# A change to a kernel

A Trainium2 kernel in raw Bass. Each change is traced through the code before it is run; then its result is given, and at the end why.

## The kernel

This version passes the check below. Parts that the changes do not touch are left out, as marked.

~~~python
import concourse.bass as bass
from concourse import mybir
from contextlib import ExitStack
def build(nc, x, pairs, weight_rows, edges, tails, mats_dram, rows_dram, bias_rows, cols, w_edge, out, N, E, F, FE):
    mats = list(mats_dram)
    fp32, bf16, fp16, i32 = mybir.dt.float32, mybir.dt.bfloat16, mybir.dt.float16, mybir.dt.int32
    ALU, ACT, AX = mybir.AluOpType, mybir.ActivationFunctionType, mybir.AxisListType
    P, U = 128, 8
    GE = P * U
    NG = -(-E // GE)
    NG += -NG % 4
    NT = NG * U
    FT, RT = E // P, E % P
    NPAD_E = NG * GE - E
# ... lines 15 to 20 left out
    AW = NP + P
    MAXK = -(-N // P) + 1
    WIN, WIN_MUL, WIN_SHIFT = 80, 205, 14
    assert all((x * WIN_MUL >> WIN_SHIFT) >= x // WIN for x in range(N + P)) and (WIN - 1) * WIN_MUL >> WIN_SHIFT == 0
# ... lines 25 to 47 left out
    with ctx:
        def sb(name, shape, dt=fp32):
            return ctx.enter_context(nc.sbuf_tensor(name, shape, dt))
        def pb(name, shape, dt=fp32):
            return ctx.enter_context(nc.psum_tensor(name, shape, dt))
        def sem(name):
            return ctx.enter_context(nc.semaphore(name))
# ... lines 55 to 57 left out
        UH, PARTS = U // 2, 6
        KE = PARTS * UH * FE
        UF4 = UH * FE
        ECH = P // UF4
        EGC = NG // ECH
        EPIECE = ((0, EGC - EGC // 2), (EGC - EGC // 2, EGC // 2))
        ECOLS, E_PARTS = EGC * 2 * P, (0, 1, 2, 0, 1, 0)
        assert P % UF4 == 0 and NG % ECH == 0 and len(E_PARTS) == PARTS and ECOLS == NT * FE
        eaT_dram = nc.dram_tensor("eaT_dram", (ECH, KE, ECOLS), bf16, kind="Internal").ap()
        keys_dram = nc.dram_tensor("keys_dram", (P, NTW), fp32, kind="Internal").ap()
        slos_dram = nc.dram_tensor("slos_dram", (P, NTW), fp16, kind="Internal").ap()
        blocks_dram = nc.dram_tensor("blocks_dram", (NBLK, P, NB * P), bf16, kind="Internal").ap()
        parts_dram = nc.dram_tensor("parts_dram", (NP, 3 * F), bf16, kind="Internal").ap()
        idx_all = sb("idx_all", [P, NG, U], i32)
        dstrel = sb("dstrel", [P, NG, U])
        X = sb("X", [P, NB, F])
        TAB = sb("TAB", [P, NB, F])
        aggX = sb("aggX", [F + 1, AW])
        aggT = aggX[0:F, :]
        spare = sb("spare", [P, NP])
# ... lines 78 to 87 stand in the diff
        identb = sb("identb", [P, P], bf16)
        iota0 = sb("iota0", [P, P])
        iotak = sb("iotak", [P, P])
        ones_row = sb("ones_row", [1, P])
        ones_bf = sb("ones_bf", [P, F + 1], bf16)
        eps_col = sb("eps_col", [P, 1])
        one_col = sb("one_col", [P, 1])
        base_row = sb("base_row", [1, NG])
# ... lines 96 to 122 left out
        ARENA = 82272 // 4
# ... lines 124 to 137 left out
        EA_END = NG * 2 * KE * 2
# ... lines 139 to 150 left out
        late = Carve(key_at, first.at)
        assert 2 * CB * F * 4 + CB * P * 4 + CB * F * 2 <= first.at - key_at - (NT - GT) * 2 - 32
        l_rows_sb = first(3 * F, bf16)
        R1 = first(F)
        tt3 = [late(CB * F).rearrange("p (b f) -> p b f", f=F) for i in range(2)]
        xT = late(CB * P)
        sq_junk = late(CB * F, bf16).rearrange("p (b f) -> p b f", f=F)
        second = Carve(0, 4 * ARENA)
# ... lines 159 to 165 stand in the diff
        rows = [second(U * F).rearrange("p (u f) -> p u f", f=F) for i in range(4)]
        oh = [second(U * P).rearrange("p (u n) -> p u n", n=P) for i in range(2)]
        big, big2, big3 = second(GE), second(GE), second(GE)
        qwin = [second(3 * F, bf16) for i in range(2)]
        rows += [r.rearrange("p (u f) -> p u f", f=F) for r in (second(U * F), work[0][:, 0:U * F])]
        third = Carve(0, 4 * ARENA)
        wadj = third(NB * PB).rearrange("p (b n) -> p b n", n=PB)
        assert third.at >= EA_END
# ... lines 174 to 177 left out
        er_out = third(GE)
# ... lines 179 to 187 left out
        dst_room = in_tab(GE // 2)
        dst_w, er_sq = dst_room[:, 0:NWG * U].bitcast(i32), dst_room.bitcast(bf16)
        ea_ring = [in_tab(n * P).bitcast(bf16)[0:KE, :].rearrange("p (g h e) -> p g h e", h=2, e=P) for _, n in EPIECE]
# ... lines 191 to 204 left out
        assert t_at + GE // 2 <= NP - NB * F and KW <= 2 * P
        ps01 = pb("ps01", [P, 8, P])
        ps23 = pb("ps23", [P, 8, P])
# ... lines 208 to 211 left out
        psA = [ps01, ps23]
        def mat(name):
            return M[0:F, mats.index(name), :]
        def bias(name):
            return brow[0:1, bias_rows.index(name), :]
        def cvec(name):
            return col[:, cols.index(name):cols.index(name) + 1]
        def flat(ap):
            return ap.rearrange("p a b -> p (a b)")
# ... lines 221 to 230 left out
        s_pad, s_dst, s_src, s_ea, s_w, s_const = sem("s_pad"), sem("s_dst"), sem("s_src"), sem("s_ea"), sem("s_w"), sem("s_const")
# ... lines 232 to 235 left out
        ea_rest = tabf[:, NT:NT + ECOLS]
        FULL_H, LAST_T = FT // UH, FT % UH
        assert FULL_H + 1 == NG * 2 and 0 < LAST_T < UH
        EA_LOADS, EA_STORES = ECH + 2, ECH * PARTS
# ... lines 240 to 253 left out
        wf, wm, wpart = [spare[0:KE, NT * FE + i * UH * F:NT * FE + (i + 1) * UH * F].rearrange("p (u f) -> p u f", f=F) for i in range(3)]
        assert NT * FE + 3 * UH * F <= NB * F
        tmin, tmax, cover = small[:, 28:29], small[:, 29:30], small[:, 30:32]
        ok, k_f, s_f, top, far, top_w, w_f = [small[0:1, 33 + i:34 + i] for i in range(7)]
        rowsel = small[0:KE, 40:43]
        BIAS_ROW = {"L0W1": "L0b1", "L0W2": "L0b2", "L2WaT": "L2b"}
# ... lines 260 to 262 left out
        windows_ps = [(ps01, ps67[:, 0:4, :]), (ps45, ps67[:, 4:8, :])]
        cover_ps, ok_ps = ps23[0:1, 1, 0:1], ps23[:, 2, 0:1]
# ... lines 265 to 280 left out
        with nc.Block() as block:
            @block.vector
            def _(eng):
# ... lines 284 to 289 left out
                def edge_weights(link):
                    eng.wait_ge(s_w, 16 * (2 + len(mats) + len(BIAS_ROW) + len(cols) + PARTS * UH))
                    eng.wait_ge(s_sel, 6)
                    link(nc.vector.tensor_copy(w6[:, :, :], wf))
                    link(nc.vector.tensor_tensor(wm, wf, w6[:, :, :], ALU.subtract))
                    link(nc.vector.tensor_scalar(wpart, w6[:, :, :], rowsel[:, 0:1], None, ALU.mult))
                    link(nc.vector.tensor_copy(w6[:, :, :], wm))
                    link(nc.vector.tensor_tensor(wf, wm, w6[:, :, :], ALU.subtract))
                    link(nc.vector.scalar_tensor_tensor(out=wpart, in0=w6[:, :, :], scalar=rowsel[:, 1:2], in1=wpart, op0=ALU.mult, op1=ALU.add))
                    link(nc.vector.tensor_copy(w6[:, :, :], wf))
# ... lines 300 to 305 stand in the diff
                eng.wait_ge(s_first, 16)
                link(nc.vector.tensor_copy(first_f, first_i))
                step["first"] = link.n
# ... lines 309 to 315 stand in the diff
                link(nc.vector.tensor_reduce(gmin, dstrel[:, :, :], AX.X, ALU.min))
                link(nc.vector.scalar_tensor_tensor(out=f_far, in0=dstf, scalar=FAR, in1=dstf, op0=ALU.is_lt, op1=ALU.mult))
                link(nc.vector.tensor_reduce(gmax, f_far.rearrange("p (g u) -> p g u", u=U), AX.X, ALU.max))
                step["groups"] = link.n
                eng.wait_ge(s_pe, 1)
                link(nc.vector.tensor_reduce(tmin[0:NG, :], ps01[0:NG, 0, :], AX.X, ALU.min))
                link(nc.vector.tensor_reduce(tmax[0:NG, :], ps01[0:NG, 4, :], AX.X, ALU.max))
                link(nc.vector.tensor_copy(spread_in[0:NG, 0, :], tmin[0:NG, :].to_broadcast([NG, P])))
                link(nc.vector.tensor_copy(spread_in[0:NG, 1, :], tmax[0:NG, :].to_broadcast([NG, P])))
# ... lines 325 to 331 left out
                link(nc.vector.tensor_copy(grpB, ps23[:, 0, 0:NG]))
# ... lines 333 to 344 left out
                link(nc.vector.tensor_tensor(base_run[0:1, :], ps23[0:1, 4, 0:NG], base_row[0:1, :], ALU.subtract))
                link(nc.vector.tensor_reduce(top, ps23[0:1, 4, 0:GFIRST], AX.X, ALU.max))
                link(nc.vector.tensor_reduce(top_w, ps23[0:1, 4, 0:WFIRST], AX.X, ALU.max))
# ... lines 348 to 358 left out
                link(nc.vector.tensor_scalar(far, far, float(WIN), None, ALU.is_lt))
# ... lines 360 to 404 left out
                    wlink(nc.vector.tensor_scalar(to, got_ps, miss_col[:, 0:1], None, ALU.add))
                for to, got_ps in turned_windows(windows_ps[1], src_w):
                    wlink(nc.vector.tensor_copy(to, got_ps))
                wlink(nc.vector.tensor_scalar(flat(grel), flat(grel), miss_col[:, 0:1], None, ALU.add))
                wlink.done()
            @block.gpsimd
            def _(eng):
                eng.memset(dst_i[:, FT:NT], int(FAR)).then_inc(s_pad, 1)
                eng.memset(flat(idx_all[:, :, :])[:, FT:NT], 0).then_inc(s_pad, 1)
                eng.memset(X[:, NB - 1:NB, :], 0.0).then_inc(s_pad, 1)
                eng.memset(wf, 0.0).then_inc(s_pad, 1)
                eng.memset(ident[:, :], 0.0).then_inc(s_const, 1)
                eng.memset(rowsel, 1.0).then_inc(s_const, 1)
                eng.iota(iota_i, pattern=[[1, P]], base=0, channel_multiplier=0).then_inc(s_const, 1)
                eng.iota(key_i, pattern=[[1, KWE]], base=0, channel_multiplier=0).then_inc(s_const, 1)
                eng.iota(bound_i, pattern=[[NVT * WN, NV]], base=0, channel_multiplier=WN).then_inc(s_const, 1)
                eng.wait_ge(s_const, 5)
                eng.affine_select(out=ident[:, :], in_=ident[:, :], compare_op=ALU.not_equal, fill=1.0,
                                  base=0, pattern=[[-1, P]], channel_multiplier=1).then_inc(s_const, 1)
                eng.memset(one_col[:, :], 1.0).then_inc(s_const, 1)
                eng.memset(lastinc[:, :], 0.0).then_inc(s_mask, 1)
                eng.memset(ones_row[:, :], 1.0).then_inc(s_mask, 1)
# ... lines 427 to 430 left out
                CU = UH * FE
# ... lines 432 to 443 left out
                            out=runs_i[0:NVT, v * 2 * P:(v + 1) * 2 * P], out_offset=None, in_=pairs[:, :],
                            in_offset=bass.IndirectOffsetOnAxis(ap=start_i[0:NVT, v:v + 1], axis=0)).then_inc(s_fetch[h], 16)
                for h in range(2):
                    fetch_runs(h, step["tile"])
                for h in range(2):
                    eng.wait_ge(s_fetch[h], 16 * HV)
                    fetch_runs(h, step["start", h])
            @block.sync
# ... lines 452 to 458 stand in the diff
                    eng.dma_start(spare[c * UF4:(c + 1) * UF4, 0:wide], edges["ea"][:, at:at + wide]).then_inc(s_ea, 16)
                eng.dma_start(spare[P - UF4:P - UF4 + LAST_T * FE, ECOLS - P:ECOLS], edges["ea_last"]).then_inc(s_ea, 16)
                eng.dma_start(spare[P - UF4 + LAST_T * FE:P - UF4 + (LAST_T + 1) * FE, ECOLS - P:ECOLS - P + RT], tails["ea"]).then_inc(s_ea, 16)
                eng.dma_start(flat(idx_all[:, :, :])[:, 0:FT], edges["src"]).then_inc(s_src, 16)
                eng.dma_start(flat(idx_all[:, :, :])[0:RT, FT:FT + 1], tails["src"].rearrange("(p u) -> p u", u=1)).then_inc(s_src, 16)
                for i, name in enumerate(bias_rows):
                    eng.dma_start(brow[0:1, i, :], rows_dram[name].rearrange("(a f) -> a f", a=1)).then_inc(s_bias, 16)
                eng.dma_start(X[:, 0:NB - 1, :], x[0:(NB - 1) * P, :].rearrange("(b p) f -> p b f", p=P)).then_inc(s_w, 16)
                eng.dma_start(X[0:N - (NB - 1) * P, NB - 1, :], x[(NB - 1) * P:N, :]).then_inc(s_w, 16)
                for i, name in enumerate(mats):
                    eng.dma_start(M[0:F, i, :], mats_dram[name]).then_inc(s_w, 16)
                for name, b in BIAS_ROW.items():
                    eng.dma_start(M[F:F + 1, mats.index(name), :], rows_dram[b].rearrange("(a f) -> a f", a=1)).then_inc(s_w, 16)
                for i, name in enumerate(cols):
                    eng.dma_start(col[:, i:i + 1], rows_dram[name].rearrange("(f a) -> f a", a=1)).then_inc(s_w, 16)
                for c in range(PARTS):
                    for u in range(UH):
                        o = (c * UH + u) * FE
                        eng.dma_start(wf[o:o + FE, u, :], w_edge).then_inc(s_w, 16)
                eng.wait_ge(s_w, 16 * (2 + len(mats) + len(BIAS_ROW) + len(cols) + PARTS * UH))
                eng.wait_ge(s_src, 32)
                for part in range(3):
                    eng.wait_ge(s_act, part + 1)
                    for row in range(PARTS):
                        if E_PARTS[row] == part:
                            for c in range(ECH):
                                eng.dma_start(eaT_dram[c, row * UF4:(row + 1) * UF4, :], ea_part[part][c * UF4:(c + 1) * UF4, :]).then_inc(s_ea6, 16)
            @block.tensor
            def _(eng):
                eng.wait_ge(s_const, 7)
                eng.wait_ge(s_dve, step["groups"])
                nc.tensor.transpose(ps01[0:NG, 0, :], gmin, ident[:, :])
                nc.tensor.transpose(ps01[0:NG, 4, :], gmax, ident[:, :]).then_inc(s_pe, 1)
                eng.wait_ge(s_dve, step["spread"])
                nc.tensor.matmul(ps23[:, 0, 0:NG], spread_in[0:NG, 0, :], ident[0:NG, 0:NG], start=True, stop=True)
                nc.tensor.matmul(ps23[:, 4, 0:NG], spread_in[0:NG, 1, :], ident[0:NG, 0:NG], start=True, stop=True).then_inc(s_pe, 1)
# ... lines 495 to 509 left out
                    last = nc.tensor.matmul(cover_ps, cover[0:NVT, h:h + 1], one_col[0:NVT, :], start=h == 0, stop=h == 1)
                last.then_inc(s_pe, 1)
                eng.wait_ge(s_dve, step["ok"])
                nc.tensor.matmul(ok_ps, ones_row[0:1, :], ok, start=True, stop=True).then_inc(s_pe, 1)
            @block.scalar
            def _(eng):
                eng.wait_ge(s_dve, step["first"])
                for v in range(NV):
                    if v:
# ... lines 519 to 525 stand in the diff
                        eng.wait_ge(s_less, after)
                    nc.scalar.activation(ea_part[part], source, ACT.Copy).then_inc(s_act, 1)
                eng.wait_ge(s_pe, 3)
                nc.scalar.activation(flat(bias_all[:, :, :]), flat(ps45[:, 0:4, :])[:, 0:5 * F], ACT.Copy).then_inc(s_bias, 1)
                eng.wait_ge(s_bias, 16 * len(bias_rows) + 1)
        def passes(eng):
            return eng.value_load(kcnt[0:1, 0:1], min_val=1, max_val=MAXW)
        def strays(eng):
            return eng.value_load(scnt[0:1, 0:1], min_val=1, max_val=MAXK * NT)
# ... lines 535 to 540 left out
        def end_pass(link):
            link(nc.vector.tensor_scalar(base_run[0:1, :], base_run[0:1, :], float(WIN), None, ALU.add))
            link(nc.vector.tensor_scalar(iotak[:, :], iotak[:, :], float(WIN), None, ALU.add))
# ... lines 544 to 548 left out
        def accumulate(eng, target, g, ps):
            at = eng.value_load(basek_i[0:1, bass.ds(g, 1)], min_val=0, max_val=NP)
            return lambda: nc.vector.tensor_tensor(target[:, bass.ds(at, WIN)], target[:, bass.ds(at, WIN)], ps, ALU.add)
# ... lines 552 to 569 left out
        LAYER = {1: "L0W1", 2: "L0W2", 3: "L1Wl1T", 4: "L1Wl2T"}
# ... lines 571 to 606 left out
        row_ps = [ps01, ps23, ps45]
# ... lines 608 to 624 left out
        with nc.Block() as block:
            @block.sync
            def _(eng):
# ... lines 628 to 673 left out
                for i, (g, n) in enumerate(EPIECE):
                    eng.dma_start(ea_ring[i].rearrange("p g h e -> p (g h e)"), eaT_dram[0, :, g * 2 * P:(g + n) * 2 * P]).then_inc(ea_in[i], 16)
# ... lines 676 to 680 left out
            def _(eng):
                S = strays(eng)
                nc.gpsimd.memset(aggX[:, NP:AW], 0.0).then_inc(zeroed, 1)
# ... lines 684 to 743 left out
            def _(eng):
                def count_row(c):
                    eng.wait_ge(counted, c + 1)
                    nc.scalar.activation(aggX[:, c * CW:(c + 1) * CW].rearrange("p (h n) -> p h n", h=2),
# ... lines 748 to 780 left out
                def node_T(r, c):
# ... lines 782 to 784 left out
                    nc.scalar.activation(xT[0:F, :], flat(ps01[0:F, 0:CB, :]), ACT.Copy).then_inc(rb_x, 1)
# ... lines 786 to 803 left out
                for c in range(NCH):
# ... lines 805 to 810 left out
                    if c == 1:
                        nc.scalar.activation(aggX[F:F + 1, 0:NP], aggX[F:F + 1, 0:NP], ACT.Sqrt, bias=one_col[F:F + 1, 0:1]).then_inc(deg_sd, 1)
# ... lines 813 to 857 left out
            def _(eng):
# ... lines 859 to 896 left out
                def stray_sums(r, n_next):
# ... lines 898 to 903 left out
                    with eng.Fori(0, S) as i:
# ... lines 905 to 912 left out
                        nc.vector.tensor_tensor(aggX[0:rows_n, bass.ds(at, P)], aggX[0:rows_n, bass.ds(at, P)], l_ps[n_next % 2][0:rows_n, :], ALU.add).then_inc(l_acc, 1)
# ... lines 914 to 997 left out
                def node_sums(r, c):
# ... lines 999 to 1002 left out
                    last = nc.vector.tensor_tensor(RB[:, b, :], ps23[:, 0:CB, 0:F], add, ALU.add)
# ... lines 1004 to 1085 left out
            def _(eng):
# ... lines 1087 to 1109 left out
                def stray_products(r, n_next):
                    with eng.Fori(0, S) as i:
# ... lines 1112 to 1118 left out
                        for part in range(3 if r else 0):
                            last = nc.tensor.matmul(l_ps[n_next % 2][0:F, :], l_rows_sb[:, part * F:(part + 1) * F], l_oh,
                                                    start=part == 0, stop=part == 2)
# ... lines 1122 to 1137 left out
                def node_T(r, c):
# ... lines 1139 to 1144 left out
                    for j in range(CB):
                        last = nc.tensor.transpose(ps01[0:F, j, :], node[:, c * CB + j, :], ident[:, :])
                    last.then_inc(rb_T, 1)
                def node_product(r, c):
# ... lines 1149 to 1152 left out
                    for j in range(CB):
                        last = nc.tensor.matmul(ps23[:, j, 0:F], xT[0:F, j * P:(j + 1) * P], mat(NODE_W[r]), start=True, stop=True)
                    last.then_inc(rb_mm, 1)
                def product(r, c):
                    k = (r - 1) * NCH + c
                    if c >= 2:
                        eng.wait_ge(prod_read, k - 1)
                    elif r > 1:
                        eng.wait_ge(prod_read, (r - 1) * NCH)
                    if r == 1 and c == 0:
                        eng.wait_ge(deg_sd, 2)
                    for j in range(CB):
# ... lines 1165 to 1171 stand in the diff
                def block_in(m):
                    eng.wait_ge(blk_in[m % 3], 16 * (m // 3 - (NBLK - m % 3 + 2) // 3 + 1))
                def chunk(n, m, c):
                    for b in range(c * CB, (c + 1) * CB):
                        last = nc.tensor.matmul(apply_ps[n % 2], blk[m % 3][:, b, :], Hs[:, b, :], start=b == 0, stop=b == NB - 1)
                    return last
                def first_pair(r, n):
                    m, ahead = (r - 1) * NBLK, 3 if r == 2 else NEARLY
# ... lines 1180 to 1292 left out
        er_ps, m_ea = sem("er_ps"), [sem("m_ea0"), sem("m_ea1")]
# ... lines 1294 to 1301 left out
        NODE_TILES = 3
        NODE_UNITS = -(-NB // NODE_TILES)
        node_xT = [work[2][0:F + 1, i * NODE_TILES * P:(i + 1) * NODE_TILES * P] for i in range(2)]
        node_T_ps = ps7[0:F, 0:NODE_TILES * P]
        node_ps = ps7[:, 0:NODE_TILES * F].rearrange("p (b f) -> p b f", f=F)
# ... lines 1307 to 1314 left out
        build_ps = [flat(t[:, 4 * i:4 * i + 4, :])[:, 0:2 * KW].rearrange("p (b d) -> p b d", d=2 * WN) for t in (ps01, ps23) for i in range(2)]
        def dense_ps(m):
            bank = ((m + 1) * (PT // 2) + 3) % 4
            return flat((ps01, ps23)[bank // 2][0:F, bank % 2 * 4:bank % 2 * 4 + 4, :])[:, 0:PB]
# ... lines 1319 to 1352 left out
        with nc.Block() as block:
# ... lines 1354 to 1372 left out
                        eng.indirect_dma_start(
                            out=wrows[k % NROW][:, u, :], out_offset=None, in_=table[:, :],
                            in_offset=bass.IndirectOffsetOnAxis(ap=idx_all[:, WFIRST + k, u:u + 1], axis=0)).then_inc(gathered[k % NROW], 16)
            @block.sync
            def _(eng):
                for c in range(1, ECH):
                    for i, (g, n) in enumerate(EPIECE):
                        eng.wait_ge(er_ps, (c - 1) * EGC + g + n)
# ... lines 1381 to 1387 stand in the diff
                eng.wait_ge(p_tab, 16 * NCH)
            @block.scalar
            def _(eng):
                def new_rows(c):
                    eng.wait_ge(p_T, c + 1)
                    if c >= 2:
                        eng.wait_ge(p_pmm, c - 1)
                    nc.scalar.activation(newT[c % 2][0:F, :], flat(ps45[0:F, 0:CB, :]), ACT.Copy).then_inc(p_xT, 1)
# ... lines 1396 to 1398 left out
                def turned_rows(i):
# ... lines 1400 to 1403 left out
                    nc.scalar.activation(node_xT[i % 2][0:F, 0:wide], node_T_ps[:, 0:wide], ACT.Copy).then_inc(nd_xT, 1)
# ... lines 1405 to 1436 left out
            def _(eng):
# ... lines 1438 to 1459 left out
                def hots(k):
                    if k >= 2:
                        eng.wait_ge(summed, k - 1)
                    for u in range(U):
                        last = nc.vector.tensor_scalar(woh[k % 2][:, u, 0:WIN], iota0[:, 0:WIN], dstrel[:, WFIRST + k, u:u + 1], wgat[:, k * U + u:k * U + u + 1],
                                                       ALU.is_equal, ALU.mult)
                    last.then_inc(gathot_up, 1)
                def node_sums(i):
# ... lines 1468 to 1470 left out
                    nc.vector.tensor_tensor(RB[:, b, :], node_ps[:, 0:len(tiles), :], X[:, b, :], ALU.add).then_inc(nd_evac, 1)
# ... lines 1472 to 1489 left out
                def into_nodes(k, dense):
# ... lines 1491 to 1496 left out
                    nc.vector.tensor_tensor(aggT[:, bass.ds(at, WIN)], aggT[:, bass.ds(at, WIN)], sum_ps[:, 0:WIN], ALU.add).then_inc(acc_done, 1)
# ... lines 1498 to 1548 left out
                def second(c):
                    link = Chain(eng, nd_link, min(4 * c + 6, 4 * NCH - 1), 1)
                    ln_second(eng, link, lambda j: X[:, c * CB + j, :], ttr[c % 2], s1r[c % 2], v1r[c % 2], c).then_inc(nd_out, 1)
                first(0)
                for c in range(1, NCH):
                    first(c)
                    second(c - 1)
                second(NCH - 1)
# ... lines 1557 to 1559 left out
            def _(eng):
                S = strays(eng)
                eng.wait_ge(w_runs, 16 * NVW)
                for v in range(NVW):
                    last = nc.tensor.transpose((ps6, ps7)[v // 4][:, v % 4 * NVT:(v % 4 + 1) * NVT], wruns[0:NVT, v * P:(v + 1) * P], ident[0:NVT, 0:NVT])
                last.then_inc(nd_bias, 1)
                def turn_rows(i):
                    if i:
                        eng.wait_ge(nd_evac, ND0 + i)
                    for j, b in enumerate(node_tiles(i)):
                        last = nc.tensor.transpose(node_T_ps[:, j * P:(j + 1) * P], X[:, b, :], ident[:, :])
                    last.then_inc(nd_T, 1)
# ... lines 1572 to 1578 stand in the diff
                    with eng.Fori(0, S) as i:
                        n = i + S * ROUNDS
                        eng.wait_ge(l_hot, n + 1)
                        eng.wait_ge(l_acc, n + 1)
                        eng.wait_ge(ws_rows, i * 16 + 16)
                        nc.tensor.matmul(sum_ps, stray_row, woh[1][:, 0, :], start=True, stop=True).then_inc(l_sum, 1)
                    eng.wait_ge(l_acc, S * (ROUNDS + 1) + 1)
                def build_tile(t):
                    eng.wait_ge(keys_up, BUILT0 + t + 1)
# ... lines 1588 to 1600 left out
                def edge_features(e):
# ... lines 1602 to 1607 left out
                    for u in range(U):
                        last = nc.tensor.matmul(er_banks[0:F, u, :], w6[:, u % UH, :], ea_ring[i][:, g - EPIECE[i][0], u // UH, :], start=True, stop=True)
                    last.then_inc(er_ps, 1)
                def sums(k):
# ... lines 1612 to 1615 left out
                    for u in range(U):
                        last = nc.tensor.matmul(sum_ps[:, 0:WIN], wrows[k % NROW][:, u, :], woh[k % 2][:, u, 0:WIN], start=u == 0, stop=u == U - 1)
# ... lines 1618 to 1636 left out
                def result_product(c):
                    if c > 1:
                        eng.wait_ge(nd_read, c - 1)
                    for j in range(CB):
                        b = c * CB + j
                        last = nc.tensor.matmul(psA[c % 2][:, j, 0:F], aggT[:, b * P:(b + 1) * P], mat("L2WbT"), start=True, stop=True)
# ... lines 1643 to 1650 left out
                def source_product(c):
# ... lines 1652 to 1654 left out
                    for j in range(CB):
                        last = nc.tensor.matmul(ps67[:, j, 0:F], newT[c % 2][0:F, j * P:(j + 1) * P], mat("Wsrc"), start=True, stop=True)
# ... lines 1657 to 1687 left out
        def edge_constants(engine, eng):
            if engine == "scalar":
                batch_stddev(eng, 0, bn_var, bn_sd, 0)
            if engine == "tensor":
                eng.wait_ge(bn_link, BN_LINKS + 4)
                nc.tensor.matmul(ps23[0:1, 0, 0:F], bcol(1), mat("Wfeat"), start=True, stop=True).then_inc(bn_pe, 1)
            if engine == "vector":
# ... lines 1695 to 1703 left out
                link(nc.vector.tensor_tensor(crow[0:1, :], ps23[0:1, 0, 0:F], bias("b_msg"), ALU.add))
                link(nc.vector.tensor_scalar(mat("Wfeat"), mat("Wfeat"), bcol(0), None, ALU.mult))
                link.done()
        EDGE_LINKS = BN_LINKS + 6
        qparts = [t[:, :].bitcast(bf16)[:, 0:CB * 3 * F].rearrange("p (b t f) -> p b t f", t=3, f=F) for t in (big, big3)]
        qst3 = [t[:, :].bitcast(bf16)[:, 0:CB * 3 * F].rearrange("p (b c) -> p b c", c=3 * F) for t in (big, big3)]
# ... lines 1710 to 1714 left out
        m_q = [sem("m_q0"), sem("m_q1")]
        Q_STORED = [16 * (NCH - NCH // 2) + 16, 16 * (NCH // 2) + 16]
        v_link = sem("v_link")
        MSG0 = NG + 24
        names = "oh ohb ohT ohTs er ers pre hs relu sq msq".split()
        q = {name: sem(f"q_{name}") for name in names}
        q_win = [sem("q_win0"), sem("q_win1")]
        q_pass, f_stat, f_deg = sem("q_pass"), sem("f_stat"), sem("f_deg")
        tabf = TAB[:, :, :].rearrange("p b f -> p (b f)")
        UF = U * F
        h32, hsum = [tabf[:, r * UF:(r + 1) * UF] for r in range(2)], big3[:, 0:UF]
        sqbuf = [work[1 + r][:, 0:UF].rearrange("p (u f) -> p u f", f=F) for r in range(2)]
        UW = U * WIN
# ... lines 1728 to 1734 stand in the diff
        NODE_AT = {NODE_MM + 2 * i: i for i in range(NADD)}
        assert NODE_SQ + NCH < NODE_BN and max(NODE_AT) + 1 < NG
        nb_var, nb_sd, nb_link, nf_add = sem("nb_var"), sem("nb_sd"), sem("nb_link"), sem("nf_add")
        NB_LINKS = BN_LINKS + 5
        sq_scratch = tabf[0:F, 2 * UF + 3 * UW:2 * UF + 3 * UW + CW]
        assert 2 * UF + 3 * UW + CW <= NB * F
        node_cols, nodes_scale = work[3][0:F, 2 * F:3 * F + 1], work[3][0:F + 1, F:2 * F]
        node_ps = [t[:, P + 1:P + 1 + NODE_TILES * F].rearrange("p (b f) -> p b f", f=F) for t in (ps6, ps7)]
        first_pass = bcol(38)
        with nc.Block() as block:
# ... lines 1745 to 1758 left out
            def _(eng):
                K = passes(eng)
                eng.wait_ge(p_split, 1)
                for r in range(2):
                    eng.dma_start(qtable[NP + r * (P // 2):NP + (r + 1) * (P // 2), :], qpad[r * (P // 2):(r + 1) * (P // 2), :]).then_inc(m_q[r], 16)
                for c in range(NCH):
                    eng.wait_ge(p_split, c + 2)
                    eng.dma_start(qtable[c * CW:(c + 1) * CW, :].rearrange("(b p) f -> p b f", p=P), qst3[c % 2]).then_inc(m_q[c % 2], 16)
                for r in range(2):
                    eng.wait_ge(m_q[r], Q_STORED[r])
                eng.dma_start(aggX[F:F + 1, 0:NP], degrow.rearrange("(a b) p -> a (b p)", a=1)).then_inc(f_deg, 16)
                eng.wait_ge(f_deg, 16)
                with eng.Fori(0, K) as k:
                    eng.wait_ge(q_pass, k + 1)
                    eng.sem_inc(loop_gate, 1)
                    for g in range(NG):
                        at = eng.value_load(basek_i[0:1, g:g + 1], min_val=0, max_val=NP)
                        eng.wait_ge(q["pre"], k * NG + g + 1)
                        eng.dma_start(qwin[g % 2][0:WIN, :], qtable[bass.ds(at, WIN), :]).then_inc(q_win[g % 2], 16)
# ... lines 1778 to 1784 stand in the diff
            @block.scalar
            def _(eng):
                K = passes(eng)
                edge_constants("scalar", eng)
                def node_rows(c):
                    eng.wait_ge(p_T, NCH + c + 1)
                    if c >= 2:
                        eng.wait_ge(p_mm, c - 1)
# ... lines 1793 to 1808 left out
                eng.wait_ge(m_q[0], Q_STORED[0])
                eng.sem_inc(loop_gate, 1)
                with eng.Fori(0, K) as k:
                    def wait(name, g):
                        eng.wait_ge(q[name], k * NG + g + 3)
                    def features(g, r):
                        wait("er", g)
                        wait("pre", g - 1)
                        nc.scalar.activation(big[0:F, :], flat(ps01[0:F, :, :]), ACT.Relu, bias=cvec("b_edge")).then_inc(q["ers"], 1)
# ... lines 1818 to 1842 left out
                            ones_below(g - NODE_SQ)
                            node_squares(g - NODE_SQ)
                        if g == NODE_BN:
                            batch_stddev(eng, 8, nb_var, nb_sd, k)
            @block.vector
            def _(eng):
                K = passes(eng)
                for name in names:
                    eng.sem_inc(q[name], 2)
# ... lines 1852 to 1857 stand in the diff
                eng.wait_ge(p_q, 1)
                def target_operands(c):
                    hi, mid, lo = (qparts[c % 2][:, :, part, :] for part in range(3))
                    link = Chain(eng, p_link, c * 4, 4)
                    eng.wait_ge(p_qmm, c + 1)
                    link(nc.vector.tensor_tensor(qf, ps45[:, 0:CB, 0:F], bias_bc[:, :].unsqueeze(1).to_broadcast([P, CB, F]), ALU.add))
                    eng.sem_inc(p_q, 1)
                    eng.wait_ge(m_q[c % 2], c // 2 * 16 + 16)
                    link(nc.vector.tensor_copy(hi, qf))
                    link(nc.vector.tensor_tensor(qf, qf, hi, ALU.subtract))
                    link(nc.vector.tensor_copy(mid, qf))
                    link.done()
                    nc.vector.tensor_tensor(lo, qf, mid, ALU.subtract).then_inc(p_split, 1)
                    eng.wait_ge(p_split, c + 2)
                for c in range(NCH):
                    target_operands(c)
                link = Chain(eng, k_link, 13, 4)
                link(nc.vector.tensor_copy(iotak[:, :], iota0[:, :]))
                link(nc.vector.tensor_copy(base_run[0:1, :], base_row[0:1, :]))
# ... lines 1877 to 1883 stand in the diff
                    vlink = Chain(eng, v_link, k * 3, 3)
                    vlink(nc.vector.tensor_scalar(flat(w_all[:, :, :]), flat(dstrel[:, :, :]), iotak[:, 0:1], 0.0, ALU.subtract, ALU.is_ge))
                    vlink(nc.vector.tensor_scalar(work[0][:, 0:NG * U], flat(dstrel[:, :, :]), iotak[:, 0:1], float(WIN), ALU.subtract, ALU.is_lt))
                    vlink(nc.vector.tensor_tensor(flat(w_all[:, :, :]), flat(w_all[:, :, :]), work[0][:, 0:NG * U], ALU.mult))
                    vlink.done()
                    eng.sem_inc(q_pass, 1)
                    def wait(name, g):
                        eng.wait_ge(q[name], k * NG + g + 3)
                    def hots(g, s, free=False):
                        if not free:
                            eng.wait_ge(summed, k * NG + MSG0 + (g + 1))
                        for u in range(U):
                            last = nc.vector.tensor_scalar(oh32[s][:, u, :], iotak[:, 0:WIN], dstrel[:, g, u:u + 1],
                                                           None, ALU.is_equal)
                        last.then_inc(q["oh"], 1)
# ... lines 1899 to 1905 stand in the diff
                        eng.wait_ge(gathered[g % NROW], k * M_GATHERED[g % NROW] + (W_GATHERED[g % NROW] + (g // NROW + 1) * (16 * U)))
                        nc.vector.tensor_tensor(hsum.rearrange("p (u f) -> p u f", f=F), ps23[:, :, 0:F], rows[g % NROW][:, :, :], ALU.add).then_inc(q["hs"], 1)
                    def accumulate_sums(g, r):
                        add = accumulate(eng, aggT, g, (ps6, ps7)[r][0:F, 0:WIN])
                        eng.wait_ge(summed, k * NG + MSG0 + g + 5)
                        eng.wait_ge(acc_done, k * NG + MSG0 + g + 2)
                        add().then_inc(acc_done, 1)
                        wait("msq", g - 1)
# ... lines 1914 to 1923 left out
                    def node_add(i):
                        tiles = slice(i * NODE_TILES, min(NB, (i + 1) * NODE_TILES))
                        nc.vector.tensor_tensor(X[:, tiles, :], X[:, tiles, :], node_ps[(NODE_MM + 2 * i) % 2][:, 0:tiles.stop - tiles.start, :], ALU.add).then_inc(nf_add, 1)
                    def step(g, nlink):
# ... lines 1928 to 1939 left out
                        if g == NODE_BN + 2:
                            nlink(nc.vector.tensor_copy(nodes_scale, node_ps[(NODE_BN + 1) % 2][0:F + 1, 0, :]))
# ... lines 1942 to 1956 left out
            def _(eng):
# ... lines 1958 to 1966 left out
                def products(c):
                    eng.wait_ge(p_xT, NCH + c + 1)
                    eng.wait_ge(p_q, c + 1)
                    for j in range(CB):
                        last = nc.tensor.matmul(ps45[:, j, 0:F], nodesT[c % 2][0:F, j * P:(j + 1) * P], mat("Wdst"), start=True, stop=True)
# ... lines 1972 to 1974 left out
                    nc.tensor.matmul(ps6[0:F, :], mat("Wnode"), nodesT[c % 2][0:F, 0:4 * P], start=True, stop=True)
                    nc.tensor.matmul(ps7[0:F, 0:CW - 4 * P], mat("Wnode"), nodesT[c % 2][0:F, 4 * P:CW], start=True, stop=True).then_inc(p_mm, 1)
                eng.wait_ge(bn_link, EDGE_LINKS)
                nc.tensor.matmul(ps45[:, 0, 0:F], ones_row[0:1, :], crow[0:1, :], start=True, stop=True).then_inc(bn_pe, 1)
                turn_nodes(0)
                for c in range(NCH):
                    if c + 1 < NCH:
                        turn_nodes(c + 1)
                    products(c)
# ... lines 1984 to 1989 stand in the diff
                    def operands(g, s):
                        r = s % 2
                        wait("ohb", g)
                        wait("ohTs", g - 1)
                        for u in range(U):
                            last = nc.tensor.transpose(ohT_ps[:, u, :], ohb[r][:, u, :], identb[:, :])
                        last.then_inc(q["ohT"], 1)
                        c, e = divmod(g, EGC)
                        if e == 0:
# ... lines 1999 to 2005 stand in the diff
                        wait("ohTs", g)
# ... lines 2007 to 2015 stand in the diff
                        if i == 0:
                            eng.wait_ge(nb_link, k * NB_LINKS + NB_LINKS)
                        for j, b in enumerate(range(i * NODE_TILES, min(NB, (i + 1) * NODE_TILES))):
                            nc.tensor.matmul(node_ps[(NODE_MM + 2 * i) % 2][:, j, :], spare[0:F + 1, b * P:(b + 1) * P], nodes_scale, start=True, stop=True)
                    def sums(g, s):
                        r = s % 2
                        wait("relu", g)
                        wait("sq", g)
# ... lines 2024 to 2028 left out
                        for u in range(U):
                            nc.tensor.matmul(ps[0:F, 0:WIN], h32[r][:, u * F:(u + 1) * F], oh32[s][:, u, :], start=(u == 0), stop=(u == U - 1))
                        if g == NODE_BN + 1:
                            eng.wait_ge(nb_link, k * NB_LINKS + NB_LINKS - 1)
                            nc.tensor.transpose(node_ps[r][0:F + 1, 0, :], node_cols, ident[0:F, 0:F])
# ... lines 2034 to 2054 left out
        ot = [big[:, 0:CB * F].rearrange("p (b f) -> p b f", f=F), big2[:, 0:CB * F].rearrange("p (b f) -> p b f", f=F)]
# ... lines 2056 to 2058 left out
        with nc.Block() as block:
# ... lines 2060 to 2066 left out
            def _(eng):
# ... lines 2068 to 2089 left out
                def second(c):
                    r = c % 2
                    link = Chain(eng, f_link, min(c + 2, NCH) * FIRST + c * LAST, LAST)
                    if c >= 2:
                        eng.wait_ge(f_dma, 16 * (c - 1))
                    ln_second(eng, link, lambda j: ot[r][:, j, :], ttf[r], s1r[r], v1r[r], c + root0).then_inc(f_out, 1)
                    link.done()
                first(0)
                for c in range(1, NCH):
                    first(c)
                    second(c - 1)
                second(NCH - 1)
            @block.tensor
            def _(eng):
# ... lines 2104 to 2106 left out
                for c in range(NCH):
                    if c >= 2:
                        eng.wait_ge(f_read, c - 1)
                    for j in range(CB):
                        b = c * CB + j
                        last = nc.tensor.matmul(psA[c % 2][:, j, 0:F], aggX[:, b * P:(b + 1) * P], sums_scale, start=True, stop=True)
# ... lines 2113 to 2124 left out
MATS = ["L0W1", "L0W2", "L1Wl1T", "L1Wr1T", "L1Wl2T", "L1Wr2T", "L2WaT", "L2WbT", "Wnode", "Wsrc", "Wdst", "Wfeat"]
ROWS = ["L0b1", "L0b2", "L1bl1", "L1bl2", "L2b", "b_msg"]
COLS = ["b_edge", "g_edge", "beta_edge", "b_node", "g_node", "beta_node", "g_msg", "beta_msg"]
def kernel(**inputs):
# ... lines 2129 to 2132 left out
    N, F = a["x"].shape
    E, FE = a["edge_attr_4"].shape
    W_msg = a["L3_gnn_W_msg"]
    mats = dict(zip(MATS, [
# ... lines 2137 to 2141 left out
    for part in ("edge", "node", "msg"):
        for kind in ("b", "g", "beta"):
            rows[f"{kind}_{part}"] = a[f"L3_gnn_{kind}_{part}"]
    nc = bacc.Bacc("TRN2", target_bir_lowering=False, num_devices=1)
    arrays = {}
    def given(name, array):
        array = np.ascontiguousarray(array)
        arrays[f"in_{name}"] = array
        return nc.dram_tensor(f"in_{name}", array.shape, mybir.dt.from_np(array.dtype), kind="ExternalInput").ap()
    x = given("x", a["x"])
    P = 128
    full = E // P
    edges, tails = {}, {}
    UH = 4
    whole, last = full // UH * UH, full % UH
    attr = a["edge_attr_4"]
    edges["ea"] = given("ea_tiles", attr[:whole * P].reshape(whole // UH, UH, P, FE).transpose(1, 3, 0, 2).reshape(UH * FE, whole // UH * P))
# ... lines 2159 to 2166 left out
    mats_dram = {k: given(k, v) for k, v in mats.items()}
# ... lines 2168 to 2172 left out
~~~

## The check

Each version is built for the chip and then run in the instruction-level simulator with its race detector on. The run must end, and the outputs must be finite and agree with the reference within bounds. A version can fail by a data race, a semaphore race, a deadlock, NaN or inf, wrong values, a read of memory that it has not written, or a refusal by the build. The simulator fills memory that was never written with NaN and refuses most reads of bytes that still belong to an earlier tile.

## Change 1, to the kernel above

~~~diff
--- before.py
+++ after.py
@@ -78,10 +78,11 @@
         rT = spare[0:F, :]
         RB = spare[:, 0:NB * F].rearrange("p (b f) -> p b f", f=F)
         ea_all = spare[:, 0:ECOLS]
-        M = sb("M", [F + 1, len(mats), F])
+        M = sb("M", [P, len(mats), F])
         brow = sb("brow", [1, len(bias_rows), F])
         col = sb("col", [F, len(cols)])
-        w6 = sb("w6", [KE, UH, F], bf16)
+        w6_all = sb("w6", [P, UH, F], bf16)
+        w6 = w6_all[0:KE, :, :]
         bias_all = sb("bias_all", [P, 5, F])
         bias_bc = sb("bias_bc", [P, F])
         ident = sb("ident", [P, P])
@@ -159,7 +160,7 @@
         ea_part = [second(ECOLS, bf16) for i in range(3)]
         assert second.at <= EA_END
         second.at = 0
-        ea_chunk = [second(ECOLS, bf16)[0:KE, :].rearrange("p (g h e) -> p g h e", h=2, e=P) for i in range(2)]
+        ea_chunk = [second(ECOLS, bf16).rearrange("p (g h e) -> p g h e", h=2, e=P) for i in range(2)]
         assert second.at <= EA_END
         second.at = EA_END
         w_all = second(NT).rearrange("p (g u) -> p g u", u=U)
@@ -300,6 +301,8 @@
                     link(nc.vector.scalar_tensor_tensor(out=wpart, in0=w6[:, :, :], scalar=rowsel[:, 2:3], in1=wpart, op0=ALU.mult, op1=ALU.add))
                     link(nc.vector.tensor_copy(w6[:, :, :], wpart))
                 nc.vector.memset(spare[P - P // 4:P, ECOLS - P:ECOLS], 0.0).then_inc(s_pad, 1)
+                nc.vector.memset(M[F:P, :, :], 0.0).then_inc(s_pad, 1)
+                nc.vector.memset(w6_all[KE:P, :, :], 0.0).then_inc(s_pad, 1)
                 eng.wait_ge(s_const, 7)
                 link(nc.vector.tensor_copy(bound[:, :], bound_i))
                 link(nc.vector.tensor_scalar(bound_lo[:, :], bound[:, :], -0.5, None, ALU.add))
@@ -309,7 +312,7 @@
                 link(nc.vector.tensor_copy(iota0[:, :], iota_i))
                 link(nc.vector.tensor_copy(identb[:, :], ident[:, :]))
                 link(nc.vector.tensor_copy(iota_key[:, 0:KWE], key_i))
-                eng.wait_ge(s_pad, 5)
+                eng.wait_ge(s_pad, 7)
                 eng.wait_ge(s_dst, 32)
                 dstf = flat(dstrel[:, :, :])
                 link(nc.vector.tensor_copy(dstf, dst_i))
@@ -452,7 +455,7 @@
             def _(eng):
                 eng.dma_start(first_i, edges["dst"][0:1, :].to_broadcast([P, FT])).then_inc(s_first, 16)
                 eng.dma_start(dst_i[:, 0:FT], edges["dst"]).then_inc(s_dst, 16)
-                eng.wait_ge(s_pad, 5)
+                eng.wait_ge(s_pad, 7)
                 eng.dma_start(dst_i[0:RT, FT:FT + 1], tails["dst"].rearrange("(p u) -> p u", u=1)).then_inc(s_dst, 16)
                 for c in range(ECH):
                     at, wide = c * ECOLS, min(ECOLS, FULL_H * P - c * ECOLS)
@@ -519,7 +522,7 @@
                         eng.wait_ge(s_sign, v)
                     nc.scalar.activation(first_lt, first_f, ACT.Sign, bias=bound_lo[:, v:v + 1], scale=-1.0,
                                          accum_out=within[:, v:v + 1]).then_inc(s_sign, 1)
-                eng.wait_ge(s_pad, 5)
+                eng.wait_ge(s_pad, 7)
                 eng.wait_ge(s_ea, 16 * EA_LOADS)
                 for part, source, after in ((0, ea_all, 0), (1, ea_rest, 1), (2, ea_rest, 2)):
                     if after:
@@ -1165,7 +1168,7 @@
                         b = c * CB + j
                         out_ps = psA[c % 2][:, j, 0:F]
                         if r < 3:
-                            last = nc.tensor.matmul(out_ps, aggX[:, b * P:(b + 1) * P], M[:, mats.index(LAYER[r]), :], start=True, stop=True)
+                            last = nc.tensor.matmul(out_ps, aggX[:, b * P:(b + 1) * P], M[0:F + 1, mats.index(LAYER[r]), :], start=True, stop=True)
                         else:
                             last = nc.tensor.matmul(out_ps, aggT[:, b * P:(b + 1) * P], mat(LAYER[r]), start=True, stop=True)
                     last.then_inc(prod, 1)
@@ -1381,7 +1384,7 @@
                         eng.dma_start(ea_ring[i].rearrange("p g h e -> p (g h e)"), eaT_dram[c, :, g * 2 * P:(g + n) * 2 * P]).then_inc(ea_in[i], 16)
                 eng.wait_ge(wapplied, PAIRS)
                 for c in range(2):
-                    eng.dma_start(ea_chunk[c].rearrange("p g h e -> p (g h e)"), eaT_dram[c, :, :]).then_inc(m_ea[c], 16)
+                    eng.dma_start(ea_chunk[c][0:KE, :, :, :].rearrange("p g h e -> p (g h e)"), eaT_dram[c, :, :]).then_inc(m_ea[c], 16)
                 for c in range(NCH):
                     eng.wait_ge(p_p, c + 1)
                     eng.dma_start(table[c * CW:(c + 1) * CW, :].rearrange("(b p) f -> p b f", p=P), TAB[:, c * CB:(c + 1) * CB, :]).then_inc(p_tab, 16)
@@ -1572,7 +1575,7 @@
                 def node_product(i):
                     eng.wait_ge(nd_xT, ND0 + i + 1)
                     for j in range(len(node_tiles(i))):
-                        last = nc.tensor.matmul(node_ps[:, j, :], node_xT[i % 2][:, j * P:(j + 1) * P], M[:, mats.index("L2WaT"), :], start=True, stop=True)
+                        last = nc.tensor.matmul(node_ps[:, j, :], node_xT[i % 2][:, j * P:(j + 1) * P], M[0:F + 1, mats.index("L2WaT"), :], start=True, stop=True)
                     last.then_inc(nd_mm, 1)
                 def stray_products():
                     eng.sem_inc(loop_gate, 1)
@@ -1728,7 +1731,8 @@
         oh32 = [o.rearrange("p (u n) -> p u n", n=WIN) for o in (
             flat(oh[0])[:, 0:UW], flat(oh[1])[:, 0:UW], *(tabf[:, 2 * UF + i * UW:2 * UF + (i + 1) * UW] for i in range(2)))]
         ohb = [tabf[:, 2 * UF + 2 * UW:2 * UF + 3 * UW].bitcast(bf16)[:, r * UW:(r + 1) * UW].rearrange("p (u n) -> p u n", n=WIN) for r in range(2)]
-        ohT_sb = big2[0:WIN, :].bitcast(bf16)[:, 0:GE].rearrange("p (u e) -> p u e", e=P)
+        ohT_sb = big2[:, 0:GE // 2].bitcast(bf16).rearrange("p (u e) -> p u e", e=P)
+        rows_zero = sem("rows_zero")
         ohT_ps = ps45[0:WIN, 0:4, :].rearrange("p b n -> p (b n)").bitcast(bf16).rearrange("p (u e) -> p u e", e=P)
         NODE_SQ, NODE_BN, NODE_MM, NODE_TILES = 4, 12, 14, 3
         NADD = -(-NB // NODE_TILES)
@@ -1778,7 +1782,7 @@
                         if g % EGC == EGC - 1:
                             c = g // EGC
                             eng.wait_ge(q["er"], k * NG + g + 3)
-                            eng.dma_start(ea_chunk[c % 2].rearrange("p g h e -> p (g h e)"), eaT_dram[(c + 2) % ECH, :, :]).then_inc(m_ea[c % 2], 16)
+                            eng.dma_start(ea_chunk[c % 2][0:KE, :, :, :].rearrange("p g h e -> p (g h e)"), eaT_dram[(c + 2) % ECH, :, :]).then_inc(m_ea[c % 2], 16)
                     for i in range(2):
                         eng.wait_ge(m_ea[i], k * (ECH // 2 * 16) + (ECH // 2 + 1) * 16)
                         eng.sem_inc(loop_gate, 1)
@@ -1852,6 +1856,10 @@
                 eng.sem_inc(acc_done, MSG0 - NWG + 2)
                 eng.sem_inc(f_stat, 1)
                 nc.vector.memset(qpad, 0.0).then_inc(p_split, 1)
+                for c in range(2):
+                    nc.vector.memset(ea_chunk[c][KE:P, :, :, :].rearrange("p g h e -> p (g h e)"), 0.0).then_inc(rows_zero, 1)
+                    nc.vector.memset(qwin[c], 0.0).then_inc(rows_zero, 1)
+                nc.vector.memset(flat(ohT_sb), 0.0).then_inc(rows_zero, 1)
                 edge_constants("vector", eng)
                 eng.wait_ge(bn_pe, 2)
                 nc.vector.tensor_copy(bias_bc[:, :], ps45[:, 0, 0:F]).then_inc(p_q, 1)
@@ -1877,7 +1885,10 @@
                 link(nc.vector.memset(msq[:, :], 0.0))
                 link(nc.vector.memset(first_pass, 1.0))
                 link.done()
-                eng.wait_ge(m_q[1], Q_STORED[1])
+                for r in range(2):
+                    eng.wait_ge(m_q[r], Q_STORED[r])
+                nc.vector.memset(big[F:P, :], 0.0).then_inc(rows_zero, 1)
+                eng.wait_ge(rows_zero, 6)
                 with eng.Fori(0, K) as k:
                     link = Chain(eng, k_link, k * 4 + 17, 4)
                     start_pass(link)
@@ -1899,7 +1910,7 @@
                     def transposed(g, r):
                         wait("ohT", g)
                         wait("pre", g - 1)
-                        nc.vector.tensor_copy(flat(ohT_sb), flat(ohT_ps)).then_inc(q["ohTs"], 1)
+                        nc.vector.tensor_copy(flat(ohT_sb[0:WIN, :, :]), flat(ohT_ps)).then_inc(q["ohTs"], 1)
                     def add_rows(g):
                         wait("pre", g)
                         wait("relu", g - 1)
@@ -1984,6 +1995,7 @@
                 eng.wait_ge(p_xT, 2 * NCH)
                 eng.wait_ge(p_r, NCH)
                 eng.wait_ge(p_q, NCH + 1)
+                eng.wait_ge(rows_zero, 6)
                 with eng.Fori(0, K) as k:
                     def wait(name, g):
                         eng.wait_ge(q[name], k * NG + g + 3)
@@ -1999,7 +2011,7 @@
                             eng.wait_ge(m_ea[c % 2], k * (ECH // 2 * 16) + (c // 2 + 1) * 16)
                         wait("ers", g - 1)
                         for u in range(U):
-                            last = nc.tensor.matmul(ps01[0:F, u, :], w6[:, u % UH, :], ea_chunk[c % 2][:, e, u // UH, :], start=True, stop=True)
+                            last = nc.tensor.matmul(ps01[0:F, u, :], w6_all[:, u % UH, :], ea_chunk[c % 2][:, e, u // UH, :], start=True, stop=True)
                         last.then_inc(q["er"], 1)
                     def preact(g, r, half):
                         wait("ers", g)
@@ -2007,9 +2019,9 @@
                         wait("hs", g - 1)
                         eng.wait_ge(q_win[r], (k * (NG // 2) + half) * 16 + 16)
                         for u in range(U):
-                            nc.tensor.matmul(ps23[:, u, 0:F], big[0:F, u * P:(u + 1) * P], mat("Wfeat"), start=True, stop=False)
+                            nc.tensor.matmul(ps23[:, u, 0:F], big[:, u * P:(u + 1) * P], M[:, mats.index("Wfeat"), :], start=True, stop=False)
                             for part in range(3):
-                                last = nc.tensor.matmul(ps23[:, u, 0:F], ohT_sb[:, u, :], qwin[r][0:WIN, part * F:(part + 1) * F],
+                                last = nc.tensor.matmul(ps23[:, u, 0:F], ohT_sb[:, u, :], qwin[r][:, part * F:(part + 1) * F],
                                                         start=False, stop=part == 2)
                         last.then_inc(q["pre"], 1)
                     def node_result(i):
~~~

### Trace

1. Hunks in order.
- `M` grows to 128 partitions. `w6_all` is [P, UH, F], and `w6` is its rows 0:KE.
- `ea_chunk` loses its 0:KE slice.
- Two vector memsets, `M[F:P]` and `w6_all[KE:P]`, raise `s_pad`. The three printed waits go from 5 to 7 (vector, sync, scalar).
- `product` and `node_product` read `M[0:F + 1, ...]`.
- Two DMAs into `ea_chunk` name 0:KE.
- `ohT_sb` covers all partitions of half of `big2`. A semaphore `rows_zero` is added.
- Vector memsets: `ea_chunk[c][KE:P]`, `qwin[c]`, `ohT_sb`, and later `big[F:P]`. Vector waits for both `m_q` semaphores and for `rows_zero` 6. Tensor waits for `rows_zero` 6.
- `transposed` writes `ohT_sb[0:WIN]`.
- The edge matmuls in `operands` and those in `preact` contract over 128 rows.

2. Shapes. The input is `edge_attr_4`; with FE = 4, UF4 = 16, ECH = 8, KE = 6*4*4 = 96. F is not printed. `flat(ps45[:, 0:4, :])[:, 0:5 * F]` gives 5F <= 512, and ScalarE already writes `aggX[F:F + 1, ...]`, so F starts a legal partition; 64 fits. `w6_all[96:128]` and `ea_chunk[c][96:128]` start at 96 with 32 partitions. `M[64:128]` and `big[64:128]` start at 64 with 64. These are ordinary ranges. Were F 32, a 96-partition access from 32 would be in question; the printed lines do not fix F.

3. Space. `M` and `w6` keep their bytes per partition, and the allocator reserves a tile's bytes on all partitions. `second(ECOLS, bf16)` advances the carve by the same amount as before. There is no growth.

4. Does `s_pad` reach 7? Gpsimd adds four (`dst_i`, `idx_all`, `X`, `wf`). Vector adds three: `spare`, `M`, `w6_all`. Total 7, all issued by vector before its first wait and by gpsimd before its wait on `s_const` 5. No cycle arises, and the value 7 can be met only with all of them in.

5. Could the `M[F:P]` memset erase a bias row? The bias DMAs `M[F:F + 1, mats.index(name), :]` are issued on sync after `eng.wait_ge(s_pad, 7)`, which includes the memset's completion. The matrices go to rows 0:F, which are disjoint. `BIAS_ROW` names L0W1, L0W2 and L2WaT only, so row F of Wfeat stays 0. Rows F:128 of Wfeat are therefore zero, and rows 0:F carry the scaled matrix.

6. Do narrowed users of `M` still match? `aggX` has F+1 rows and now meets `M[0:F + 1]`; `node_xT` has F+1 rows and likewise. `mat()` already slices 0:F. Contraction sizes agree.

7. `w6` writes in `edge_weights` hit rows 0:96, the memset rows 96:128. `er_banks` matmuls still use `w6` with `ea_ring` at KE rows. In the last loop `w6_all[:, u % UH, :]` meets `ea_chunk` with 128 rows, the upper 32 of both being zero.

8. Is the `ea_chunk` memset ordered with what lived there? The bytes belonged to `ea_part` and `wadj`, among others, used in earlier blocks; the memset stands in a later block, and the stores out of `ea_part`, which are DMAs, must have been waited for through `s_ea6` as well, in lines left out. The DMAs started earlier through `m_ea[c]` write rows 0:96 only, so even one in flight is disjoint. The reload in the loop also writes `ea_chunk[c % 2][0:KE...]`, so the zeros survive every turn and pass.

9. `rows_zero` count: the loop over c gives 2*2 = 4, `ohT_sb` makes 5, `big[F:P]` makes 6. Both waits ask for 6. The vector wait is after its own last increment; tensor's is after `p_q` NCH+1 and needs nothing from tensor beyond that point. Vector's new wait on `m_q[0]` is Q_STORED[0], which sync's stores reach after the vector's own `p_split` increments. No deadlock.

10. `big[F:P]`: `qst3[0]` is a view of `big` on all partitions, read by store DMAs. The memset comes after `eng.wait_ge(m_q[r], Q_STORED[r])` for r = 0 and 1. The Trainium skill's DMA page says the full increment means the data has landed, so the reads are over. Without r = 0 that would be open; the changed loop closes it. ScalarE's `features` writes `big[0:F, :]`, disjoint.

11. `qwin`: the memset covers 128 rows, and the window DMA writes 0:80. Could the first DMA pass the memset? Sync waits `q_pass` k+1 = 1, raised by vector only after its wait for `rows_zero` 6. Ordered. Rows 80:128 stay zero in both slots.

12. `ohT_sb`: the early memset of `big2[:, 0:512]` as bf16. `transposed` rewrites rows 0:80. Does anything between write rows 80:128 with fp32 bits? That would matter, because a low half read as bf16 can be NaN, and NaN times the zero of `qwin` is NaN. `qparts` and `qst3` use `big` and `big3`, not `big2`. The definitions of `qf`, `qpad` and `nodesT` are in left-out lines. `nodesT` is read on rows 0:F, and with F = 64 such rows would lie below 80. `qf` spans all P partitions, so its place is the open item; so is `qpad`, whose store DMAs would collide with the `qwin` memset if they shared bytes. Nothing printed puts either there.

13. Sizes in `preact`: `big[:, u*P:(u+1)*P]` and `M[:, Wfeat, :]`, both fp32 with K = 128; `ohT_sb[:, u, :]` and `qwin[r][:, ...]`, both bf16 with K = 128. The output stays `ps23[:, u, 0:F]` with the same start and stop flags. GE bf16 elements are 512 fp32 words, 8*128 after the rearrange. `flat(ohT_sb[0:WIN])` is [80, 1024], as is `flat(ohT_ps)`.

14. One more semaphore is taken against the 256 on the core, of which some are reserved. The total cannot be formed from the printed lines.

15. Weighing. Every new row has a writer before its first read, the counts 7 and 6 match, and added products are zero. The riskiest access is the read of `ohT_sb` rows 80:128, zeroed early in the block; `eng.wait_ge(rows_zero, 6)` orders it, leaving only the unseen placement of `qf`. The later, waited memset of `big` shows the aliased buffer treated separately. The forecast is a pass.

Verdict before the run: it passes the check (chance of passing: 77 in 100).

### Result

The version passed the check. It also gave the right result on a Trainium2 chip.

## Why change 1 passed

A near version failed with a data race:

~~~text
RaceCondition: Serialization hazard (Pool instruction with Q7 core 6 writing SBUF partitions 96-111 then Pool instruction with Q7 core 0 writing SBUF partitions 96-111): the earlier instruction is Pool instruction #7 and engine Pool is only synchronized with Pool instructions through #4 when the current instruction issues; two Q7 cores both reading, or both writing, the same 16 SBUF partitions at the same time can corrupt data and hang the Pool engine (seen on trn2 hardware). Make the Pool engine wait for the earlier instruction's completion before it issues the current one.
Earlier instruction:
[cut]
~~~

From that version to this one:

~~~diff
--- before.py
+++ after.py
@@ -302,4 +302,6 @@
                     link(nc.vector.tensor_copy(w6[:, :, :], wpart))
                 nc.vector.memset(spare[P - P // 4:P, ECOLS - P:ECOLS], 0.0).then_inc(s_pad, 1)
+                nc.vector.memset(M[F:P, :, :], 0.0).then_inc(s_pad, 1)
+                nc.vector.memset(w6_all[KE:P, :, :], 0.0).then_inc(s_pad, 1)
                 eng.wait_ge(s_const, 7)
                 link(nc.vector.tensor_copy(bound[:, :], bound_i))
@@ -415,6 +417,4 @@
                 eng.memset(X[:, NB - 1:NB, :], 0.0).then_inc(s_pad, 1)
                 eng.memset(wf, 0.0).then_inc(s_pad, 1)
-                eng.memset(M[F:P, :, :], 0.0).then_inc(s_pad, 1)
-                eng.memset(w6_all[KE:P, :, :], 0.0).then_inc(s_pad, 1)
                 eng.memset(ident[:, :], 0.0).then_inc(s_const, 1)
                 eng.memset(rowsel, 1.0).then_inc(s_const, 1)
~~~

The easiest place to break is the engine that zeroes the new rows of `M` and `w6_all`. Here VectorE does it: `nc.vector.memset(M[F:P, :, :], 0.0)` and `nc.vector.memset(w6_all[KE:P, :, :], 0.0)`. The near version differs only in issuing both from `eng.memset` in the gpsimd block, right after the memsets of `X` and `wf`, with no wait between.

The message gives one rule: two Q7 cores may not write the same 16 partitions at once. It also names cores 6 and 0 for the same partitions 96-111, which fits cores counted from each Pool instruction's start partition. A full-height memset from partition 0 gives 96-111 to core 6; one starting at 96 gives them to core 0. The different tiles do not help. `KE` is 96 if `FE` is 4, so the `w6_all` memset fits. The `M` memset fits if `F` is 96; with `F` 64 it would clash at 64-79 first, core 4 against core 0. The message cuts off the pair, so which memset it was stays likely only.

The other new zeros are also VectorE work, counted by `rows_zero`. `eng.wait_ge(m_q[r], Q_STORED[r])` for both r finishes the stores out of `big` before its rows are cleared.

The trace in hindsight. The forecast was right. Steps 4, 5, 9, 10 and 11 carry it; recounted, `s_pad` gets 4 from Pool plus 3 from VectorE = 7, and `rows_zero` 4 + 1 + 1 = 6. What is missing is the near version's hazard: no step asks why the two memsets stand on VectorE, or which Q7 cores neighbouring Pool memsets would use. Step 2 rests on unprinted `FE` and `F`; the message makes 96 for `F` likelier than the supposed 64, and step 12's remark about rows below 80 depended on 64. Steps 8 and 12 also rest on left-out lines. The pass settles the doubts on the placement of `qf` and `qpad` and on the semaphore total for this version.

To carry over. When a memset that starts above partition 0 is added for padding rows, check its engine: on Pool, map Q7 cores from each instruction's start partition and compare them with unfinished Pool neighbours, even where the tiles differ.
